# A change to a kernel

A Trainium2 kernel in Tile for eight cores. Each change is traced through the code before it is run; then its result is given, and at the end why.

## The inputs

From the reference program:

~~~python
kernel_name = 'mk_seq_preln_d1_jaxref_r8_f91847'
_drawn_inputs = setup_float32
def setup_float32(seed: int=0):
    np.random.seed(seed)
    _w = jnp.asarray
    def _L0_attn_setup():
        import jax, jax.numpy as jnp
        import numpy as np
        H = 8
        LN_EPS = 1e-05
        key = jax.random.key(0)
        ks = jax.random.split(key, 4)
        B, S, D = (4, 256, 128)
        x = jax.random.normal(ks[0], (B, S, D), dtype=jnp.float32)
        sc = 1.0 / np.sqrt(D)
        Wq = jax.random.normal(ks[1], (D, D), dtype=jnp.float32) * sc
        Wk = jax.random.normal(ks[2], (D, D), dtype=jnp.float32) * sc
        Wv = jax.random.normal(ks[3], (D, D * H), dtype=jnp.float32) * sc
        return {'x': x, 'Wq': Wq, 'bq': jnp.zeros((D,), jnp.float32), 'Wk': Wk, 'bk': jnp.zeros((D,), jnp.float32), 'Wv': Wv, 'bv': jnp.zeros((D * H,), jnp.float32), 'gamma': jnp.ones((D,), jnp.float32), 'beta': jnp.zeros((D,), jnp.float32)}
    _L0_attn_in = _L0_attn_setup()
    def _L0_ffn_setup():
        import jax, jax.numpy as jnp
        import numpy as np
        E = 8
        TOP_K = 2
        D = 128
        DFF = 4 * D
        key = jax.random.key(0)
        ks = jax.random.split(key, 6)
        b, s = (4, 128)
        x = jax.random.normal(ks[0], (b, s, D), dtype=jnp.float32)
        centroids = jax.random.normal(ks[1], (E, D), dtype=jnp.float32)
        W1 = jax.random.normal(ks[2], (E, D, DFF), dtype=jnp.float32) * (1.0 / np.sqrt(D))
        b1 = jax.random.normal(ks[3], (E, DFF), dtype=jnp.float32) * 0.01
        W2 = jax.random.normal(ks[4], (E, DFF, D), dtype=jnp.float32) * (1.0 / np.sqrt(DFF))
        b2 = jax.random.normal(ks[5], (E, D), dtype=jnp.float32) * 0.01
        return {'x': x, 'centroids': centroids, 'W1': W1, 'b1': b1, 'W2': W2, 'b2': b2}
    _L0_ffn_in = _L0_ffn_setup()
    _d = {'L0_attn_x': _L0_attn_in['x'], 'L0_attn_Wq': _L0_attn_in['Wq'], 'L0_attn_bq': _L0_attn_in['bq'], 'L0_attn_Wk': _L0_attn_in['Wk'], 'L0_attn_bk': _L0_attn_in['bk'], 'L0_attn_Wv': _L0_attn_in['Wv'], 'L0_attn_bv': _L0_attn_in['bv'], 'L0_attn_gamma': _L0_attn_in['gamma'], 'L0_attn_beta': _L0_attn_in['beta'], 'L0_ffn_centroids': _L0_ffn_in['centroids'], 'L0_ffn_W1': _L0_ffn_in['W1'], 'L0_ffn_b1': _L0_ffn_in['b1'], 'L0_ffn_W2': _L0_ffn_in['W2'], 'L0_ffn_b2': _L0_ffn_in['b2']}
    _x0 = _d['L0_attn_x']
    _d['L0_attn_x'] = jax.random.normal(jax.random.fold_in(jax.random.key(0), 1), (32, 256, 128), dtype=_x0.dtype)
    del _x0
    return _d
def setup_float32(seed=0):
    import zlib
    import numpy as np
    out = dict(_drawn_inputs(seed))
    spreads = {'L0_attn_bq': (0.0, 0.1),
     'L0_attn_bk': (0.0, 0.8),
     'L0_attn_bv': (0.0, 0.1),
     'L0_attn_gamma': (1.0, 0.2),
     'L0_attn_beta': (0.0, 0.1)}
    factors = {'L0_ffn_b1': 8.0, 'L0_ffn_b2': 8.0}
    for name, (base, spread) in spreads.items():
        noise = np.random.default_rng([zlib.crc32(name.encode()), seed]).standard_normal(out[name].shape)
        drawn = base * np.exp(spread * noise) if base else spread * noise
        out[name] = jnp.asarray(drawn.astype(out[name].dtype))
    for name, factor in factors.items():
        out[name] = (out[name] * factor).astype(out[name].dtype)
    return out
def setup_inputs():
    return {k: jnp.asarray(v).astype(jnp.bfloat16) for k, v in setup_float32(0).items()}
~~~

## The kernel

This version passes the check below. Lines that stand in the diff are not repeated here, as marked.

~~~python
# ... lines 1 to 4 stand in the diff
BF16 = mybir.dt.bfloat16
I32 = mybir.dt.int32
U32 = mybir.dt.uint32
ACT = mybir.ActivationFunctionType
ALU = mybir.AluOpType
AX = mybir.AxisListType
ENG = mybir.EngineType
EPS = 1e-5
SHIFT = 2.0
SUM_LO, SUM_HI = 2.0 ** -6, 6.0e4
CAP = 64
ALL = [list(range(8))]
def input_shard_spec():
    return {"L0_attn_x": (("core_a", "core_b", "hbm"), None, None)}
def kernel(tc, ins, outs):
    nc = tc.nc
    with (
        tc.sbuf_pool(name="const", bufs=1) as cp,
        tc.sbuf_pool(name="work", bufs=2) as wp,
        tc.psum_pool(name="psA", bufs=2) as psA,
        tc.psum_pool(name="psB", bufs=2) as psB,
        tc.psum_pool(name="psC", bufs=2) as psC,
        tc.manual_schedule(engines={ENG.Activation}),
    ):
        K(tc, ins, outs, cp, wp, psA, psB, psC).run()
class K:
    def __init__(self, tc, ins, outs, cp, wp, psA, psB, psC):
        self.tc, self.nc = tc, tc.nc
        self.ins, self.out = ins, outs[0]
        self.cp, self.wp, self.psA, self.psB, self.psC = cp, wp, psA, psB, psC
    def prologue(self):
        nc, cp, ins = self.nc, self.cp, self.ins
        x = ins["L0_attn_x"]
        self.xa = cp.tile([128, 4, 2, 128], BF16, name="xa")
        xav = x.rearrange("b (p j) d -> p b j d", j=2)
        vecs = cp.tile([128, 3], BF16, name="vecs")
# ... lines 41 to 138 stand in the diff
        cc = cp.tile([8, 128], F32, name="cc")
        nc.vector.tensor_scalar(cc[:], cen[:], ca[:, 1:2], None, op0=ALU.subtract)
        pcc = self.psC.tile([128, 8], F32, tag="c", name="pcc")
# ... lines 142 to 148 stand in the diff
        for j in range(2):
            nc.vector.bn_stats(st[:, j], self.xa[:, b, j])
            nc.vector.bn_aggr(mv[:, j], st[:, j])
        rs = wp.tile([128, 2], F32, name="rs")
# ... lines 153 to 264 stand in the diff
            nc.vector.max(m8[:, t], sg[:, t])
# ... lines 266 to 276 stand in the diff
        M = wp.tile([128, 4, 8], F16, name="M")
# ... lines 278 to 386 stand in the diff
~~~

## The check

Each version is built for the chip and then run in the instruction-level simulator with its race detector on. The run must end, and the outputs must be finite and agree with the reference within bounds. A version can fail by a data race, a semaphore race, a deadlock, NaN or inf, wrong values, a read of memory that it has not written, or a refusal by the build. The simulator fills memory that was never written with NaN and refuses most reads of bytes that still belong to an earlier tile. Tile gives a tile its slot at its first write; tiles of one tag take their slots in the order in which the code first writes them, while other ready work may be reordered; a deadlock over slots is found when the kernel is built. The race detector takes semaphore waits and drains, with what follows from them, as order. Queue order serves between TensorE's matmuls and transposes, except in the row-tile case below; on another engine it does not order a compute instruction's write after an earlier compute instruction's read, whatever the distance. It also counts as data races, when nothing orders them, two engines on one PSUM bank and 32-partition quadrant, reads included; two matmuls from different row tiles of one tiling mode into one bank and quadrant; and two Pool instructions in which different Q7 cores both read or both write the same 16 partitions, the cores being counted from each operand's start partition. A wait on an engine's compute instruction covers its earlier compute instructions. Most reads of SBUF or PSUM bytes last written under another tensor's name are refused, padding included.

## Change 1, to the kernel above

~~~diff
--- before.py
+++ after.py
@@ -1,4 +1,5 @@
 from concourse import mybir
+from concourse.libnrt import PhysicalAddress, get_dma_mask_from_physical, logical_to_physical_core_id
 from concourse.masks import make_identity
 F32 = mybir.dt.float32
 F16 = mybir.dt.float16
@@ -41,98 +42,108 @@
         self.wq = cp.tile([128, 128], BF16, name="wq")
         wk = cp.tile([128, 128], BF16, name="wk")
         wv = cp.tile([128, 1024], BF16, name="wv")
-        bvr = cp.tile([1, 1024], BF16, name="bvr")
-        nc.sync.dma_start(out=self.xa[:, 0], in_=xav[:, 0])
-        nc.scalar.dma_start(out=wk[:], in_=ins["L0_attn_Wk"][:, :])
-        nc.sync.dma_start(out=vecs[:, 0:1], in_=ins["L0_attn_gamma"][:, None])
-        nc.scalar.dma_start(out=self.xa[:, 1:4], in_=xav[:, 1:4])
-        nc.sync.dma_start(out=vecs[:, 1:2], in_=ins["L0_attn_beta"][:, None])
-        nc.gpsimd.dma_start(out=self.wq[:], in_=ins["L0_attn_Wq"][:, :])
-        nc.sync.dma_start(out=vecs[:, 2:3], in_=ins["L0_attn_bq"][:, None])
-        nc.sync.dma_start(out=wv[:], in_=ins["L0_attn_Wv"][:, :])
-        nc.gpsimd.dma_start(out=bvr[:], in_=ins["L0_attn_bv"][None, :])
-        self.xr = cp.tile([128, 2, 2, 256], BF16, name="xr")
-        xv = x.rearrange("(q b2) (h4 g a2 par) d -> q b2 h4 a2 g (par d)", q=2, g=2, h4=4, a2=16)
-        self.ov = self.out.rearrange("(r q b2) (h4 g a2 par) d -> q b2 h4 a2 r g (par d)", q=2, b2=2, g=2, h4=4, a2=16)
-        for h4 in range(4):
-            for b2 in range(2):
-                p0 = h4 * 32 + b2 * 16
-                for g in range(2):
-                    nc.sync.dma_start(out=self.xr[p0:p0 + 16, :, g], in_=xv[:, b2, h4, :, g].rearrange("q a f -> a q f"))
+        bvr = cp.tile([128, 8], BF16, name="bvr")
         cen = cp.tile([8, 128], BF16, name="cen")
         b1r = cp.tile([8, 128, 4], BF16, name="b1r")
         self.b2t = cp.tile([128, 4, 128], BF16, name="b2t")
-        nc.gpsimd.dma_start(out=cen[:], in_=ins["L0_ffn_centroids"][:, :])
-        nc.gpsimd.dma_start(out=b1r[:], in_=ins["L0_ffn_b1"].rearrange("e (p c) -> e p c", c=4))
+        self.w1 = cp.tile([128, 8, 128, 4], BF16, name="w1")
+        self.w2 = cp.tile([128, 8, 4, 128], BF16, name="w2")
+        nc.sync.dma_start(out=self.xa[:, 0], in_=xav[:, 0])
+        nc.gpsimd.dma_start(out=vecs[:, 0:1], in_=ins["L0_attn_gamma"][:, None])
+        nc.scalar.dma_start(out=wk[:], in_=ins["L0_attn_Wk"][:, :])
+        nc.gpsimd.dma_start(out=vecs[:, 1:2], in_=ins["L0_attn_beta"][:, None])
+        nc.sync.dma_start(out=self.xa[:, 1], in_=xav[:, 1])
+        nc.scalar.dma_start(out=self.wq[:], in_=ins["L0_attn_Wq"][:, :])
+        nc.sync.dma_start(out=wv[:], in_=ins["L0_attn_Wv"][:, :])
+        nc.scalar.dma_start(out=vecs[:, 2:3], in_=ins["L0_attn_bq"][:, None])
+        nc.sync.dma_start(out=self.xa[:, 2:4], in_=xav[:, 2:4])
+        nc.sync.dma_start(out=bvr[:], in_=ins["L0_attn_bv"].rearrange("(o i) -> o i", i=8))
+        nc.sync.dma_start(out=cen[:], in_=ins["L0_ffn_centroids"][:, :])
+        nc.sync.dma_start(out=b1r[:], in_=ins["L0_ffn_b1"].rearrange("e (p c) -> e p c", c=4))
+        for e in range(0, 8, 4):
+            nc.sync.dma_start(out=self.w1[:, e:e + 4], in_=ins["L0_ffn_W1"][e:e + 4].rearrange("e d (p c) -> d e p c", c=4))
+            nc.sync.dma_start(out=self.w2[:, e:e + 4], in_=ins["L0_ffn_W2"][e:e + 4].rearrange("e (p c) d -> p e c d", c=4))
         b2v = ins["L0_ffn_b2"].rearrange("(eh el) d -> el eh d", el=2)
         for el in range(2):
-            nc.gpsimd.dma_start(out=self.b2t[64 * el:64 * el + 64], in_=b2v[el].unsqueeze(0).to_broadcast([64, 4, 128]))
-        self.w1 = cp.tile([128, 8, 128, 4], BF16, name="w1")
-        self.w2 = cp.tile([128, 8, 4, 128], BF16, name="w2")
-        for e in range(0, 8, 4):
-            nc.gpsimd.dma_start(out=self.w1[:, e:e + 4], in_=ins["L0_ffn_W1"][e:e + 4].rearrange("e d (p c) -> d e p c", c=4))
-            nc.gpsimd.dma_start(out=self.w2[:, e:e + 4], in_=ins["L0_ffn_W2"][e:e + 4].rearrange("e (p c) d -> p e c d", c=4))
+            nc.sync.dma_start(out=self.b2t[64 * el:64 * el + 64], in_=b2v[el].unsqueeze(0).to_broadcast([64, 4, 128]))
+        self.idh = cp.tile([128, 128], F16, name="idh")
+        make_identity(nc, self.idh[:])
         self.mhalf = cp.tile([128, 1], F32, name="mhalf")
         nc.vector.memset(self.mhalf[:], -0.5)
         self.nshift = cp.tile([128, 1], F32, name="nshift")
         nc.vector.memset(self.nshift[:], -SHIFT)
-        self.ecol = cp.tile([128, 1], F32, name="ecol")
-        nc.vector.memset(self.ecol[:], 2.718281828459045)
+        self.wkg = cp.tile([128, 2, 4, 2, 16], BF16, name="wkg")
+        nc.vector.memset(self.wkg[:], 0.0)
+        for g in range(2):
+            nc.scalar.copy(self.wkg[:, g, :, g], wk[:].rearrange("d (h g k) -> d h g k", h=4, g=2)[:, :, g])
+        self.vecf = cp.tile([128, 3], F32, name="vecf")
+        nc.vector.tensor_copy(self.vecf[:], vecs[:])
+        ones_row = cp.tile([1, 128], F16, name="ones_row")
+        nc.vector.memset(ones_row[:], 1.0)
         self.ones = cp.tile([128, 1], F32, name="ones")
         nc.vector.memset(self.ones[:], 1.0)
-        ones_row = cp.tile([1, 128], F16, name="ones_row")
-        nc.vector.memset(ones_row[:], 1.0)
+        self.vs = cp.tile([128, 4, 2, 8, 32], F16, name="vs")
+        self.pm = cp.tile([128, 2, 2, 4, 2, 16], BF16, name="pm")
+        self.late = (wv, bvr, ones_row, cen, b1r)
+        self.qT = cp.tile([128, 4, 256], F16, name="qT")
+        self.kT = cp.tile([128, 2, 4, 256], F16, name="kT")
+        self.x1 = cp.tile([128, 2, 4, 128], F32, name="x1")
+        self.rc = cp.tile([128, 4, 16, 1], F32, name="rc")
+        self.u = cp.tile([128, 2, 4, 128], F16, name="u")
+        self.G = cp.tile([128, 2, 4, 8], F16, name="G")
+        self.posm = cp.tile([128, 2, 4, 8], F16, name="posm")
+        self.ob = cp.tile([128, 2, 4, 128], BF16, name="ob")
+        self.ug = cp.tile([128, 2, 8, 4, CAP], F16, name="ug")
+        self.ot = cp.tile([128, 2, 4, 4, 128], F16, name="ot")
+        self.Y = cp.tile([128, 2, 4, 4, 128], BF16, name="Y")
+    def consts_b(self):
+        nc, cp = self.nc, self.cp
         self.idf = cp.tile([128, 128], F32, name="idf")
-        make_identity(nc, self.idf[:])
-        self.idh = cp.tile([128, 128], F16, name="idh")
-        nc.gpsimd.tensor_copy(self.idh[:], self.idf[:])
-        idb = cp.tile([8, 8], BF16, name="idb")
-        nc.gpsimd.tensor_copy(idb[:], self.idf[0:8, 0:8])
-        self.wkg = cp.tile([128, 2, 4, 2, 16], BF16, name="wkg")
-        nc.gpsimd.memset(self.wkg[:], 0.0)
+        nc.gpsimd.tensor_copy(self.idf[:], self.idh[:])
+        self.idb = cp.tile([8, 8], BF16, name="idb")
+        nc.gpsimd.tensor_copy(self.idb[:], self.idh[0:8, 0:8])
+        nc.gpsimd.memset(self.pm[:], 0.0)
+        idv = self.idh[:].rearrange("p (h c a) -> p h c a", h=4, c=2)
         for g in range(2):
-            nc.gpsimd.tensor_copy(self.wkg[:, g, :, g], wk[:].rearrange("d (h g k) -> d h g k", h=4, g=2)[:, :, g])
-        self.vecf = cp.tile([128, 3], F32, name="vecf")
-        nc.vector.tensor_copy(self.vecf[:], vecs[:])
-        self.vs = cp.tile([128, 4, 2, 8, 32], F16, name="vs")
-        nc.gpsimd.memset(self.vs[:, 0], 1.0)
-        nc.gpsimd.memset(self.vs[:, 1:4], 1.0)
-        self.iota = cp.tile([128, CAP], F16, name="iota")
-        nc.gpsimd.iota(self.iota[:], pattern=[[1, CAP]], base=1, channel_multiplier=0, allow_small_or_imprecise_dtypes=True)
+            for b2 in range(2):
+                nc.gpsimd.tensor_copy(self.pm[:, g, b2, :, b2], idv[:, :, g])
+    def consts_c(self):
+        nc, cp = self.nc, self.cp
+        self.iota = cp.tile([128, CAP, 8], F16, name="iota")
+        nc.gpsimd.iota(self.iota[:], pattern=[[1, CAP], [0, 8]], base=1, channel_multiplier=0, allow_small_or_imprecise_dtypes=True)
         self.iota8 = cp.tile([128, 8], F32, name="iota8")
         nc.gpsimd.iota(self.iota8[:], pattern=[[1, 8]], base=0, channel_multiplier=0, allow_small_or_imprecise_dtypes=True)
         self.lstr = cp.tile([128, 128], F16, name="lstr")
         nc.gpsimd.memset(self.lstr[:], 1.0)
         nc.gpsimd.affine_select(out=self.lstr[:], in_=self.lstr[:], pattern=[[1, 128]], compare_op=ALU.is_gt,
                                 fill=0.0, base=0, channel_multiplier=-1)
-        self.late = (wv, bvr, ones_row, cen, b1r, idb)
-        self.qT = cp.tile([128, 4, 256], F16, name="qT")
-        self.kT = cp.tile([128, 2, 4, 256], F16, name="kT")
-        self.x1 = cp.tile([128, 2, 4, 128], F32, name="x1")
-        self.u = cp.tile([128, 2, 4, 128], F16, name="u")
-        self.G = cp.tile([128, 2, 4, 8], F16, name="G")
-        self.posm = cp.tile([128, 2, 4, 8], F32, name="posm")
-        self.ob = cp.tile([128, 2, 4, 128], BF16, name="ob")
-        self.stat = cp.tile([128, 3, 4], F32, name="stat")
     def vweights(self):
         nc, cp = self.nc, self.cp
         wv, bvr, ones_row, *_ = self.late
-        wvs = cp.tile([128, 128], F16, name="wvs")
+        self.ones_row = ones_row
+        idw = cp.tile([128, 128], BF16, name="idw")
+        nc.vector.tensor_copy(idw[:], self.idh[:])
+        pw = self.psC.tile([128, 128], F32, tag="c", name="pw")
+        wvv = wv[:].rearrange("d (o i) -> d o i", i=8)
+        for i in range(8):
+            nc.tensor.matmul(pw[:], lhsT=idw[:], rhs=wvv[:, :, i], start=(i == 0), stop=(i == 7))
+        self.wvs = cp.tile([128, 128], F16, name="wvs")
+        nc.scalar.copy(self.wvs[:], pw[:])
+        cvc = cp.tile([128, 1], F16, name="cvc")
         with nc.allow_low_precision("fp32 adder, fp16 result"):
-            nc.vector.tensor_reduce(wvs[:], wv[:].rearrange("d (o i) -> d o i", i=8), axis=AX.X, op=ALU.add)
-        cv = cp.tile([1, 128], F16, name="cv")
-        with nc.allow_low_precision("fp32 adder, fp16 result"):
-            nc.vector.tensor_reduce(cv[:], bvr[:].rearrange("d (o i) -> d o i", i=8), axis=AX.X, op=ALU.add)
-        self.wvs, self.cv, self.ones_row = wvs, cv, ones_row
+            nc.vector.tensor_reduce(cvc[:], bvr[:], axis=AX.X, op=ALU.add)
+        pcv = self.psC.tile([1, 128], F16, tag="c", name="pcv")
+        nc.tensor.transpose(pcv[:], cvc[:], self.idh[:])
+        self.cv = cp.tile([1, 128], F16, name="cv")
+        nc.scalar.copy(self.cv[:], pcv[:])
     def fweights(self):
         nc, cp = self.nc, self.cp
-        *_, cen, b1r, idb = self.late
-        pcen = self.psC.tile([128, 5, 8], BF16, tag="c", name="pcen")
-        nc.tensor.transpose(pcen[:, 0], cen[:], idb[:])
+        *_, cen, b1r = self.late
+        pcen = self.psC.tile([128, 4, 8], BF16, tag="c", name="pcen")
         for c in range(4):
-            nc.tensor.transpose(pcen[:, 1 + c], b1r[:, :, c], idb[:])
+            nc.tensor.transpose(pcen[:, c], b1r[:, :, c], self.idb[:])
         self.b1T = cp.tile([128, 4, 8], F32, name="b1T")
-        nc.vector.tensor_copy(self.b1T[:], pcen[:, 1:5])
+        nc.vector.tensor_copy(self.b1T[:], pcen[:])
         ca = cp.tile([8, 2], F32, name="ca")
         nc.vector.tensor_reduce(ca[:, 0:1], cen[:], axis=AX.X, op=ALU.add)
         nc.vector.tensor_scalar(ca[:, 1:2], ca[:, 0:1], 1.0 / 128, None, op0=ALU.mult)
@@ -142,7 +153,7 @@
         nc.tensor.transpose(pcc[:], cc[:], self.idf[0:8, 0:8])
         self.cenT = cp.tile([128, 8], F32, name="cenT")
         nc.vector.tensor_copy(self.cenT[:], pcc[:])
-    def ln_proj(self, b):
+    def ln(self, b):
         nc, wp = self.nc, self.wp
         st = wp.tile([128, 2, 6], F32, name="st")
         mv = wp.tile([128, 2, 2], F32, name="mv")
@@ -153,112 +164,129 @@
         nc.vector.tensor_scalar(rs[:], mv[:, :, 1], 1.0 + EPS, EPS * EPS, op0=ALU.mult, op1=ALU.add)
         nc.gpsimd.tensor_tensor(rs[:], rs[:], self.mhalf[:].to_broadcast([128, 2]), op=ALU.pow)
         xh = wp.tile([128, 2, 128], F16, name="xh")
-        eng = nc.vector
-        for j in range(2):
-            eng.tensor_scalar(xh[:, j], self.xa[:, b, j], mv[:, j, 0:1], rs[:, j:j + 1], op0=ALU.subtract, op1=ALU.mult)
+        for j in range(2):
+            nc.vector.tensor_scalar(xh[:, j], self.xa[:, b, j], mv[:, j, 0:1], rs[:, j:j + 1], op0=ALU.subtract, op1=ALU.mult)
         pt = self.psC.tile([128, 2, 128], F16, tag="c", name="pt")
         for j in range(2):
             nc.tensor.transpose(pt[:, j], xh[:, j], self.idh[:])
-        xT = wp.tile([128, 2, 128], F16, name="xT")
-        nc.vector.tensor_scalar(xT[:], pt[:], self.vecf[:, 0:1], self.vecf[:, 1:2], op0=ALU.mult, op1=ALU.add)
+        self.xT = wp.tile([128, 2, 128], F16, name="xT")
+        nc.vector.tensor_scalar(self.xT[:], pt[:], self.vecf[:, 0:1], self.vecf[:, 1:2], op0=ALU.mult, op1=ALU.add)
+        return self.xT
+    def proj_qk(self, b, xT):
+        nc = self.nc
         xTf = xT[:].rearrange("d j p -> d (j p)")
-        pq = self.psB.tile([128, 256], F32, tag="b", name="pq")
-        pk = self.psA.tile([128, 2, 256], F32, tag="a", name="pk")
-        nc.tensor.matmul(pq[:], lhsT=self.wq[:], rhs=xTf, start=True, stop=True)
+        pk = self.psC.tile([128, 2, 256], F32, tag="c", name="pk")
         for g in range(2):
             nc.tensor.matmul(pk[:, g], lhsT=self.wkg[:, g].rearrange("d h g k -> d (h g k)"), rhs=xTf, start=True, stop=True)
-        nc.vector.tensor_scalar(
-            self.qT[:, b].rearrange("k (pr j a) -> k j a pr", pr=8, j=2),
-            pq[:].rearrange("k (j a pr) -> k j a pr", j=2, a=16), self.vecf[:, 2:3], None, op0=ALU.add)
+        pq = self.psC.tile([128, 256], F32, tag="c", name="pq")
+        nc.tensor.matmul(pq[:], lhsT=self.wq[:], rhs=xTf, start=True, stop=True)
         if b < 2:
             nc.scalar.copy(self.kT[:, :, b], pk[:])
         else:
             nc.vector.tensor_copy(self.kT[:, :, b], pk[:])
-        if b == 0:
-            self.vweights()
+        nc.vector.tensor_scalar(
+            self.qT[:, b].rearrange("k (pr j a) -> k j a pr", pr=8, j=2),
+            pq[:].rearrange("k (j a pr) -> k j a pr", j=2, a=16), self.vecf[:, 2:3], None, op0=ALU.add)
+    def proj_v(self, b, xT):
+        nc = self.nc
         pv = self.psC.tile([128, 2, 128], F32, tag="c", name="pvp")
         for j in range(2):
             nc.tensor.matmul(pv[:, j], lhsT=xT[:, j], rhs=self.wvs[:], start=True, stop=False)
             nc.tensor.matmul(pv[:, j], lhsT=self.ones_row[:], rhs=self.cv[:], start=False, stop=True)
+        nc.gpsimd.memset(self.vs[:, b, :, :, 16:32], 1.0)
         nc.vector.tensor_copy(self.vs[:, b, :, :, 0:16], pv[:].rearrange("t j (h k) -> t j h k", h=8))
-    def probs(self, b, g, true_max):
-        nc, wp = self.nc, self.wp
-        pT = wp.tile([128, 4, 2, 256], F16, name="pT")
-        for hp in range(2):
-            ps = self.psA.tile([128, 2, 2, 256], F32, tag="a", name="ps")
-            for j in range(2):
-                for hh in range(2):
-                    h = 2 * hp + hh
-                    k = self.kT[32 * h:32 * h + 32, g, b]
-                    q = self.qT[32 * h:32 * h + 32, b]
-                    if not true_max:
-                        nc.tensor.matmul(ps[:, hh, j], lhsT=k[:, j * 128:(j + 1) * 128], rhs=q, start=True, stop=True)
-                    else:
-                        nc.tensor.matmul(ps[:, hh, j], lhsT=q[:, j * 128:(j + 1) * 128], rhs=k, start=True, stop=True)
-            if not true_max:
-                nc.scalar.activation(pT[:, 2 * hp:2 * hp + 2], ps[:], ACT.Exp, bias=self.nshift[:], scale=0.25)
-                continue
-            mx = wp.tile([128, 2, 2], F32, name="mx")
-            nc.vector.tensor_reduce(mx[:], ps[:], axis=AX.X, op=ALU.max)
-            nc.vector.tensor_scalar(mx[:], mx[:], -0.25, None, op0=ALU.mult)
-            p = wp.tile([128, 2, 2, 256], F16, name="p")
-            pp = self.psC.tile([128, 2, 2, 2, 128], F16, tag="c", name="pp")
+    def scores(self, b, g, hp, true_max=False):
+        nc = self.nc
+        ps = self.psA.tile([128, 2, 2, 256], F32, tag="a", name="ps")
+        for j in range(2):
             for hh in range(2):
-                for s in range(2):
-                    nc.scalar.activation(p[:, hh, s], ps[:, hh, s], ACT.Exp, bias=mx[:, hh, s:s + 1], scale=0.25)
-                    for j in range(2):
-                        nc.tensor.transpose(pp[:, hh, j, s], p[:, hh, s, j * 128:(j + 1) * 128], self.idh[:])
-            nc.vector.tensor_copy(pT[:, 2 * hp:2 * hp + 2], pp[:].rearrange("t h j s c -> t h j (s c)"))
+                h = 2 * hp + hh
+                k = self.kT[32 * h:32 * h + 32, g, b]
+                q = self.qT[32 * h:32 * h + 32, b]
+                if not true_max:
+                    nc.tensor.matmul(ps[:, hh, j], lhsT=k[:, j * 128:(j + 1) * 128], rhs=q, start=True, stop=True)
+                else:
+                    nc.tensor.matmul(ps[:, hh, j], lhsT=q[:, j * 128:(j + 1) * 128], rhs=k, start=True, stop=True)
+        return ps
+    def probs(self, ps, true_max=False):
+        nc, wp = self.nc, self.wp
+        pT = wp.tile([128, 2, 2, 256], F16, name="pT", bufs=3)
+        if not true_max:
+            nc.scalar.activation(pT[:], ps[:], ACT.Exp, bias=self.nshift[:], scale=0.25)
+            return pT
+        mx = wp.tile([128, 2, 2], F32, name="mx")
+        nc.vector.tensor_reduce(mx[:], ps[:], axis=AX.X, op=ALU.max)
+        nc.vector.tensor_scalar(mx[:], mx[:], -0.25, None, op0=ALU.mult)
+        p = wp.tile([128, 2, 2, 256], F16, name="p")
+        pp = self.psC.tile([128, 2, 2, 2, 128], F16, tag="c", name="pp")
+        for hh in range(2):
+            for s in range(2):
+                nc.scalar.activation(p[:, hh, s], ps[:, hh, s], ACT.Exp, bias=mx[:, hh, s:s + 1], scale=0.25)
+                for j in range(2):
+                    nc.tensor.transpose(pp[:, hh, j, s], p[:, hh, s, j * 128:(j + 1) * 128], self.idh[:])
+        nc.vector.tensor_copy(pT[:], pp[:].rearrange("t h j s c -> t h j (s c)"))
         return pT
-    def attn(self, q, g, true_max=False):
-        nc, wp = self.nc, self.wp
-        po = self.psB.tile([128, 2, 256], F32, tag="b", name="po")
+    def new_po(self):
+        return self.psB.tile([128, 2, 256], F32, tag="b", name="po")
+    def pv(self, po, pT, b, g, hp):
+        nc = self.nc
+        for j in range(2):
+            for hh in range(2):
+                h = 2 * hp + hh
+                nc.tensor.matmul(po[32 * h:32 * h + 32, b % 2], lhsT=self.vs[:, b, j, 2 * h + g], rhs=pT[:, hh, j],
+                                 start=(j == 0), stop=(j == 1))
+    def post(self, po, q, g):
+        nc, wp = self.nc, self.wp
+        px = self.psC.tile([128, 256], F32, tag="c", name="pxr")
         for b2 in range(2):
-            b = 2 * q + b2
-            pT = self.probs(b, g, true_max)
-            for hp in range(2):
-                for j in range(2):
-                    for hh in range(2):
-                        h = 2 * hp + hh
-                        nc.tensor.matmul(po[32 * h:32 * h + 32, b2], lhsT=self.vs[:, b, j, 2 * h + g], rhs=pT[:, h, j],
-                                         start=(j == 0), stop=(j == 1))
+            nc.tensor.matmul(px[:], lhsT=self.pm[:, g, b2].rearrange("p h c a -> p (h c a)"),
+                             rhs=self.xa[:, 2 * q + b2].rearrange("p j d -> p (j d)"), start=(b2 == 0), stop=(b2 == 1))
         at = wp.tile([128, 16, 32], F32, name="at")
         nc.vector.transpose(at[:].rearrange("p s k -> p (s k)"), po[:].rearrange("p b2 (s a) -> p s b2 a", s=16))
-        sums = at[:, :, 16]
-        if not true_max:
-            nc.vector.tensor_reduce(self.stat[:, 0, 2 * q + g:2 * q + g + 1], sums, axis=AX.X, op=ALU.min)
-            nc.vector.tensor_reduce(self.stat[:, 1, 2 * q + g:2 * q + g + 1], sums, axis=AX.X, op=ALU.max)
-        rc = wp.tile([128, 16, 1], F32, name="rc")
-        nc.vector.reciprocal(rc[:], at[:, :, 16:17])
+        rc = self.rc[:, 2 * q + g]
+        nc.vector.reciprocal(rc, at[:, :, 16:17])
         an = wp.tile([128, 16, 16], F32, name="an")
-        nc.vector.tensor_tensor(an[:], at[:, :, 0:16], rc[:].to_broadcast([128, 16, 16]), op=ALU.mult)
-        nc.gpsimd.tensor_tensor(self.x1[:, q, 2 * g:2 * g + 2].rearrange("p par d -> p (par d)"),
-                                an[:].rearrange("p s k -> p (s k)"), self.xr[:, q, g], op=ALU.add)
-    def route(self, q):
+        nc.vector.tensor_tensor(an[:], at[:, :, 0:16], rc.to_broadcast([128, 16, 16]), op=ALU.mult)
+        nc.vector.tensor_tensor(self.x1[:, q, 2 * g:2 * g + 2].rearrange("p par d -> p (par d)"),
+                                an[:].rearrange("p s k -> p (s k)"), px[:], op=ALU.add)
+    def attn_true_max(self, q, g):
+        po = self.new_po()
+        for b2 in range(2):
+            for hp in range(2):
+                b = 2 * q + b2
+                self.pv(po, self.probs(self.scores(b, g, hp, True), True), b, g, hp)
+        self.post(po, q, g)
+    def route_a(self, q, g):
         nc, wp = self.nc, self.wp
         x1 = self.x1[:, q]
-        px = self.psC.tile([128, 4, 128], F32, tag="c", name="px")
-        xt = wp.tile([128, 4, 128], F32, name="xt")
-        st = wp.tile([128, 4, 6], F32, name="st2")
-        mv = wp.tile([128, 4, 2], F32, name="mv2")
-        for t in range(4):
-            nc.tensor.transpose(px[:, t], x1[:, t], self.idf[:])
-            nc.vector.bn_stats(st[:, t], x1[:, t])
-            nc.vector.bn_aggr(mv[:, t], st[:, t])
-        rs = wp.tile([128, 4], F32, name="rs2")
-        nc.vector.tensor_scalar(rs[:], mv[:, :, 1], EPS, None, op0=ALU.add)
-        nc.gpsimd.tensor_tensor(rs[:], rs[:], self.mhalf[:].to_broadcast([128, 4]), op=ALU.pow)
-        nc.vector.tensor_copy(xt[:], px[:])
+        if g == 0:
+            self.r_st = wp.tile([128, 4, 6], F32, name="st2")
+            self.r_mv = wp.tile([128, 4, 2], F32, name="mv2")
+            self.r_rs = wp.tile([128, 4], F32, name="rs2")
+            self.r_xt = wp.tile([128, 4, 128], F32, name="xt")
+        px = self.psC.tile([128, 2, 128], F32, tag="c", name="px")
+        for i in range(2):
+            t = 2 * g + i
+            nc.vector.bn_stats(self.r_st[:, t], x1[:, t])
+            nc.vector.bn_aggr(self.r_mv[:, t], self.r_st[:, t])
+            nc.tensor.transpose(px[:, i], x1[:, t], self.idf[:])
+        s = slice(2 * g, 2 * g + 2)
+        nc.vector.tensor_scalar(self.r_rs[:, s], self.r_mv[:, s, 1], EPS, None, op0=ALU.add)
+        nc.gpsimd.tensor_tensor(self.r_rs[:, s], self.r_rs[:, s], self.mhalf[:].to_broadcast([128, 2]), op=ALU.pow)
+        nc.vector.tensor_copy(self.r_xt[:, s], px[:])
+        for t in (2 * g, 2 * g + 1):
+            nc.gpsimd.tensor_scalar(self.u[:, q, t], x1[:, t], self.r_mv[:, t, 0:1], self.r_rs[:, t:t + 1], op0=ALU.subtract, op1=ALU.mult)
+    def route_b(self, q):
+        nc, wp = self.nc, self.wp
+        rs, xt = self.r_rs, self.r_xt
         pl = self.psC.tile([128, 4, 8], F32, tag="c", name="pl")
         for t in range(4):
             nc.tensor.matmul(pl[:, t], lhsT=xt[:, t], rhs=self.cenT[:], start=True, stop=True)
         sg = wp.tile([128, 4, 8], F32, name="sg")
-        nc.vector.scalar_tensor_tensor(sg[:], pl[:], -1.0, rs[:].unsqueeze(2).to_broadcast([128, 4, 8]), op0=ALU.mult, op1=ALU.mult)
-        nc.gpsimd.tensor_tensor(sg[:], self.ecol[:].unsqueeze(2).to_broadcast([128, 4, 8]), sg[:], op=ALU.pow)
+        nc.vector.tensor_tensor(sg[:], pl[:], rs[:].unsqueeze(2).to_broadcast([128, 4, 8]), op=ALU.mult)
+        nc.scalar.activation(sg[:], sg[:], ACT.Exp, scale=-1.0)
         nc.vector.tensor_scalar(sg[:], sg[:], 1.0, None, op0=ALU.add)
         nc.vector.reciprocal(sg[:], sg[:])
-        for t in range(4):
-            nc.gpsimd.tensor_scalar(self.u[:, q, t], x1[:, t], mv[:, t, 0:1], rs[:, t:t + 1], op0=ALU.subtract, op1=ALU.mult)
         m8 = wp.tile([128, 4, 8], F32, name="m8")
         i8 = wp.tile([128, 4, 8], U32, name="i8")
         for t in range(4):
@@ -266,11 +294,6 @@
             nc.vector.max_index(i8[:, t], m8[:, t], sg[:, t])
         ix = wp.tile([128, 2, 4], F32, name="ix")
         nc.vector.tensor_copy(ix[:].rearrange("p k t -> p t k"), i8[:, :, 0:2])
-        den = wp.tile([128, 4], F32, name="den")
-        nc.vector.tensor_tensor(den[:], m8[:, :, 0], m8[:, :, 1], op=ALU.add)
-        nc.vector.reciprocal(den[:], den[:])
-        w = wp.tile([128, 2, 4], F32, name="w")
-        nc.vector.tensor_tensor(w[:].rearrange("p k t -> p t k"), m8[:, :, 0:2], den[:].unsqueeze(2).to_broadcast([128, 4, 2]), op=ALU.mult)
         oh = wp.tile([128, 2, 4, 8], F32, name="oh")
         nc.vector.tensor_tensor(oh[:].rearrange("p k t e -> p (k t) e"), ix[:].rearrange("p k t -> p (k t)").unsqueeze(2).to_broadcast([128, 8, 8]),
                                 self.iota8[:].unsqueeze(1).to_broadcast([128, 8, 8]), op=ALU.is_equal)
@@ -278,109 +301,197 @@
         nc.vector.tensor_tensor(M[:], oh[:, 0], oh[:, 1], op=ALU.add)
         pr = self.psC.tile([128, 32], F32, tag="c", name="pr")
         nc.tensor.matmul(pr[:], lhsT=self.lstr[:], rhs=M[:].rearrange("p t e -> p (t e)"), start=True, stop=True)
+        den = wp.tile([128, 4], F32, name="den")
+        nc.vector.tensor_tensor(den[:], m8[:, :, 0], m8[:, :, 1], op=ALU.add)
+        nc.vector.reciprocal(den[:], den[:])
+        w = wp.tile([128, 2, 4], F32, name="w")
+        nc.vector.tensor_tensor(w[:].rearrange("p k t -> p t k"), m8[:, :, 0:2], den[:].unsqueeze(2).to_broadcast([128, 4, 2]), op=ALU.mult)
+        nc.vector.scalar_tensor_tensor(self.posm[:, q].rearrange("p t e -> p (t e)"), pr[:], 1.0, M[:].rearrange("p t e -> p (t e)"), op0=ALU.add, op1=ALU.mult)
         nc.vector.tensor_tensor(oh[:].rearrange("p k t e -> p (k t) e"), oh[:].rearrange("p k t e -> p (k t) e"),
                                 w[:].rearrange("p k t -> p (k t)").unsqueeze(2).to_broadcast([128, 8, 8]), op=ALU.mult)
         nc.vector.tensor_tensor(self.G[:, q], oh[:, 0], oh[:, 1], op=ALU.add)
-        posm = self.posm[:, q].rearrange("p t e -> p (t e)")
-        nc.vector.scalar_tensor_tensor(posm, pr[:], 1.0, M[:].rearrange("p t e -> p (t e)"), op0=ALU.add, op1=ALU.mult)
-        nc.vector.tensor_reduce(self.stat[:, 2, q:q + 1], posm, axis=AX.X, op=ALU.max)
-    def moe(self, q, rnd, dst):
-        nc, wp = self.nc, self.wp
-        ug = wp.tile([128, 8, 4, CAP], F16, name="ug")
-        ot = wp.tile([128, 4, 4, 128], F16, name="ot")
+    def dispatch(self, q, rnd=0, act=False):
+        nc, wp = self.nc, self.wp
         pos = self.posm[:, q]
         if rnd:
-            p2 = wp.tile([128, 4, 8], F32, name="p2")
+            p2 = wp.tile([128, 4, 8], F16, name="p2")
             nc.vector.tensor_scalar(p2[:], pos, float(-CAP * rnd), None, op0=ALU.add)
             pos = p2[:]
+        copy = nc.scalar.copy if act else nc.vector.tensor_copy
         for t in range(4):
-            oh = wp.tile([128, 8, CAP], F16, name="ohd", bufs=4)
-            nc.vector.tensor_tensor(oh[:], self.iota[:].unsqueeze(1).to_broadcast([128, 8, CAP]),
-                                    pos[:, t].unsqueeze(2).to_broadcast([128, 8, CAP]), op=ALU.is_equal)
-            pu = self.psC.tile([128, 8, CAP], F32, tag="c", name="pu")
-            nc.tensor.matmul(pu[:].rearrange("p e c -> p (e c)"), lhsT=self.u[:, q, t], rhs=oh[:].rearrange("p e c -> p (e c)"), start=True, stop=True)
-            nc.vector.tensor_copy(ug[:, :, t], pu[:])
-            og = wp.tile([128, 8, CAP], F16, name="og", bufs=4)
-            nc.gpsimd.tensor_tensor(og[:], oh[:], self.G[:, q, t].unsqueeze(2).to_broadcast([128, 8, CAP]), op=ALU.mult)
+            oh = wp.tile([128, CAP, 8], F16, name="ohd", bufs=4)
+            nc.vector.tensor_tensor(oh[:], self.iota[:], pos[:, t].unsqueeze(1).to_broadcast([128, CAP, 8]), op=ALU.is_equal)
+            pu = self.psC.tile([128, CAP, 8], F32, tag="c", name="pu")
+            nc.tensor.matmul(pu[:].rearrange("p c e -> p (c e)"), lhsT=self.u[:, q, t], rhs=oh[:].rearrange("p c e -> p (c e)"), start=True, stop=True)
+            copy(self.ug[:, q, :, t], pu[:].rearrange("p c e -> p e c"))
+            og = wp.tile([128, CAP, 8], F16, name="og", bufs=4)
+            eng = nc.gpsimd if q == 0 else nc.vector
+            eng.tensor_tensor(og[:], oh[:], self.G[:, q, t].unsqueeze(1).to_broadcast([128, CAP, 8]), op=ALU.mult)
             po = self.psC.tile([128, 4, 128], F16, tag="c", name="pot")
             for eh in range(4):
-                nc.tensor.transpose(po[:, eh], og[:, 2 * eh:2 * eh + 2].rearrange("p e c -> p (e c)"), self.idh[:])
-            nc.vector.tensor_copy(ot[:, t], po[:])
-        Y = wp.tile([128, 4, 4, 128], BF16, name="Y")
-        for eh in range(4):
-            hs = wp.tile([128, 2, 4, 4 * CAP], BF16, name="hs")
-            for el in range(2):
-                e = 2 * eh + el
-                ph = self.psA.tile([128, 4, 4 * CAP], F32, tag="a", name="ph")
-                for c in range(4):
-                    nc.tensor.matmul(ph[:, c], lhsT=self.w1[:, e, :, c], rhs=ug[:, e].rearrange("d t c -> d (t c)"), start=True, stop=True)
-                    nc.scalar.activation(hs[:, el, c], ph[:, c], ACT.Gelu, bias=self.b1T[:, c, e:e + 1])
-            py = self.psB.tile([128, 4, 128], F32, tag="b", name="py")
-            for t in range(4):
-                for c in range(4):
-                    for el in range(2):
-                        nc.tensor.matmul(py[64 * el:64 * el + 64, t], lhsT=hs[:, el, c, t * CAP:(t + 1) * CAP],
-                                         rhs=self.w2[:, 2 * eh + el, c], start=(c == 0), stop=(c == 3))
-            nc.vector.tensor_tensor(Y[:, eh], py[:], self.b2t[:, eh].unsqueeze(1).to_broadcast([128, 4, 128]), op=ALU.add)
-        pc = self.psB.tile([128, 4, 128], F32, tag="b", name="pc")
+                nc.tensor.transpose(po[:, eh], og[:, :, 2 * eh:2 * eh + 2].rearrange("p c e -> p e c"), self.idh[:])
+            copy(self.ot[:, q, t], po[:])
+    def ffn1(self, q, e, hs):
+        nc = self.nc
+        ph = self.psA.tile([128, 4, 4 * CAP], F32, tag="a", name="ph")
+        for c in range(4):
+            nc.tensor.matmul(ph[:, c], lhsT=self.w1[:, e, :, c], rhs=self.ug[:, q, e].rearrange("d t c -> d (t c)"), start=True, stop=True)
+        for c in range(4):
+            nc.scalar.activation(hs[:, e % 2, c], ph[:, c], ACT.Gelu, bias=self.b1T[:, c, e:e + 1])
+    def ffn2(self, q, eh, hs):
+        nc = self.nc
+        py = self.psB.tile([128, 4, 128], F32, tag="b", name="py")
+        for t in range(4):
+            for c in range(4):
+                for el in range(2):
+                    nc.tensor.matmul(py[64 * el:64 * el + 64, t], lhsT=hs[:, el, c, t * CAP:(t + 1) * CAP],
+                                     rhs=self.w2[:, 2 * eh + el, c], start=(c == 0), stop=(c == 3))
+        nc.vector.tensor_tensor(self.Y[:, q, eh], py[:], self.b2t[:, eh].unsqueeze(1).to_broadcast([128, 4, 128]), op=ALU.add)
+    def new_hs(self):
+        return self.wp.tile([128, 2, 4, 4 * CAP], BF16, name="hs")
+    def combine(self, q, dst):
+        nc = self.nc
+        pc = self.psC.tile([128, 4, 128], F32, tag="c", name="pc")
         for t in range(4):
             for eh in range(4):
-                nc.tensor.matmul(pc[:, t], lhsT=ot[:, t, eh], rhs=Y[:, eh, t], start=(eh == 0), stop=(eh == 3))
+                nc.tensor.matmul(pc[:, t], lhsT=self.ot[:, q, t, eh], rhs=self.Y[:, q, eh, t], start=(eh == 0), stop=(eh == 3))
         nc.vector.tensor_tensor(dst, pc[:], self.x1[:, q], op=ALU.add)
+    def moe(self, q, rnd, dst):
+        self.dispatch(q, rnd)
+        for eh in range(4):
+            hs = self.new_hs()
+            self.ffn1(q, 2 * eh, hs)
+            self.ffn1(q, 2 * eh + 1, hs)
+            self.ffn2(q, eh, hs)
+        self.combine(q, dst)
     def flag(self):
         nc, wp = self.nc, self.wp
         a = wp.tile([128, 3], F32, name="fa")
-        nc.vector.tensor_reduce(a[:, 0:1], self.stat[:, 0], axis=AX.X, op=ALU.min)
-        nc.vector.tensor_reduce(a[:, 1:2], self.stat[:, 1], axis=AX.X, op=ALU.max)
-        nc.vector.tensor_reduce(a[:, 2:3], self.stat[:, 2, 0:2], axis=AX.X, op=ALU.max)
-        nc.vector.tensor_scalar(a[:, 0:1], a[:, 0:1], SUM_LO, None, op0=ALU.is_ge)
-        nc.vector.tensor_scalar(a[:, 1:2], a[:, 1:2], SUM_HI, None, op0=ALU.is_le)
+        nc.vector.tensor_reduce(a[:, 0:1], self.rc[:].rearrange("p q s o -> p (q s o)"), axis=AX.X, op=ALU.max)
+        nc.vector.tensor_reduce(a[:, 1:2], self.rc[:].rearrange("p q s o -> p (q s o)"), axis=AX.X, op=ALU.min)
+        nc.vector.tensor_reduce(a[:, 2:3], self.posm[:].rearrange("p q t e -> p (q t e)"), axis=AX.X, op=ALU.max)
+        nc.vector.tensor_scalar(a[:, 0:1], a[:, 0:1], 1.0 / SUM_LO, None, op0=ALU.is_le)
+        nc.vector.tensor_scalar(a[:, 1:2], a[:, 1:2], 1.0 / SUM_HI, None, op0=ALU.is_ge)
         nc.vector.tensor_scalar(a[:, 2:3], a[:, 2:3], float(CAP), None, op0=ALU.is_le)
         pf = self.psC.tile([1, 3], F32, tag="c", name="pf")
         nc.tensor.matmul(pf[:], lhsT=self.ones[:], rhs=a[:], start=True, stop=True)
         fs = wp.tile([1, 1], F32, name="fs")
         nc.vector.tensor_reduce(fs[:], pf[:], axis=AX.X, op=ALU.add)
-        fi = self.cp.tile([1, 1], I32, name="fi")
-        nc.vector.tensor_scalar(fi[:], fs[:], 383.5, None, op0=ALU.is_lt)
-        return nc.values_load(fi[0:1, 0:1], min_val=0, max_val=1)
-    def send(self, q):
+        self.fi = self.cp.tile([1, 1], I32, name="fi")
+        nc.vector.tensor_scalar(self.fi[:], fs[:], 383.5, None, op0=ALU.is_lt)
+    def fallback(self):
         nc, tc = self.nc, self.tc
-        every = self.cp.tile([128, 8, 4, 128], BF16, name=f"every{q}")
-        with tc.collective(replica_groups=ALL, shared_outs=[every[:]], sems=1) as cc:
-            (recv,) = cc.sems
-            inc = cc.remote_dma_broadcast_einops(every[:], self.ob[:, q], remote_sem=recv, repeat="R p t f -> S p R t f")
-            cc.wait_inc(recv, inc, acquire=[every[:]])
-        for h4 in range(4):
-            for b2 in range(2):
-                p0 = h4 * 32 + b2 * 16
-                for g in range(2):
-                    eng = nc.scalar if (b2 and q) else nc.sync
-                    eng.dma_start(out=self.ov[q, b2, h4, :, :, g], in_=every[p0:p0 + 16, :, 2 * g:2 * g + 2].rearrange("a r par f -> a r (par f)"))
-    def run(self):
-        tc = self.tc
-        self.prologue()
-        self.ln_proj(0)
-        self.ln_proj(1)
-        self.attn(0, 0)
-        self.ln_proj(2)
-        self.attn(0, 1)
-        self.ln_proj(3)
-        self.attn(1, 0)
-        self.fweights()
-        self.route(0)
-        self.attn(1, 1)
-        self.route(1)
-        self.moe(0, 0, self.ob[:, 0])
-        bad = self.flag()
+        bad = nc.values_load(self.fi[0:1, 0:1], min_val=0, max_val=1)
         with tc.If(bad > 0):
             for q in range(2):
                 for g in range(2):
-                    self.attn(q, g, true_max=True)
+                    self.attn_true_max(q, g)
             for q in range(2):
-                self.route(q)
-            self.moe(0, 1, self.x1[:, 0])
+                for g in range(2):
+                    self.route_a(q, g)
+                self.route_b(q)
+            for q in range(2):
+                self.moe(q, 1, self.x1[:, q])
             self.moe(0, 0, self.ob[:, 0])
-            self.moe(1, 1, self.x1[:, 1])
-        self.send(0)
-        self.moe(1, 0, self.ob[:, 1])
-        self.send(1)
+            self.dispatch(1)
+            for e in range(2):
+                self.ffn1(1, e, self.hs10)
+    def send(self, cc, q, buf):
+        nc, tc = self.nc, self.tc
+        bv = buf.rearrange("r b2 (h4 g a2 par) d -> r h4 b2 a2 g (par d)", h4=4, g=2, a2=16)
+        ov = self.out.rearrange("(r q b2) t d -> q r b2 (t d)", q=2, b2=2)
+        sem = cc.sems[q]
+        phys = logical_to_physical_core_id
+        for arm in tc.SwitchCoreId([ENG.Pool, ENG.SP], n=512):
+            r = arm.logical % 8
+            cores = [phys(arm.logical - r + i, arm.node_id_4) for i in range(8)]
+            root = PhysicalAddress.from_phys(cores[0])
+            masks = [get_dma_mask_from_physical(c, cores[0]) for c in cores]
+            cc.remote_dma(bv[r], self.ob[:, q], remote_sem=sem, pid=root.pnc, routing_id=root.rid, dma_engine_mask=masks[r])
+            if r == 0:
+                cc.wait_inc(sem, sum(bin(m).count("1") for m in masks), acquire=[buf[:]])
+                for k in range(2):
+                    nc.sync.dma_start(out=ov[q, 4 * k:4 * k + 4], in_=buf[4 * k:4 * k + 4].rearrange("r b t d -> r b (t d)"))
+    def run(self):
+        nc, tc = self.nc, self.tc
+        self.prologue()
+        xT = {0: self.ln(0)}
+        self.proj_qk(0, xT[0])
+        units = [(b, g, hp) for b in (0, 1) for g in (0, 1) for hp in (0, 1)]
+        units += [(b, g, hp) for g in (0, 1) for b in (2, 3) for hp in (0, 1)]
+        po = {}
+        ps = self.scores(*units[0])
+        xT[1] = self.ln(1)
+        self.vweights()
+        self.proj_v(0, xT[0])
+        for i, (b, g, hp) in enumerate(units):
+            if i + 1 < len(units):
+                ps_next = self.scores(*units[i + 1])
+            pT = self.probs(ps)
+            q = b // 2
+            if (q, g) not in po:
+                po[q, g] = self.new_po()
+            self.pv(po[q, g], pT, b, g, hp)
+            ps = ps_next
+            if i == 0:
+                self.consts_b()
+                self.proj_qk(1, xT[1])
+                self.proj_v(1, xT[1])
+            if i == 1:
+                xT[2] = self.ln(2)
+            if i == 2:
+                self.consts_c()
+                self.proj_qk(2, xT[2])
+                self.proj_v(2, xT[2])
+                xT[3] = self.ln(3)
+            if i == 4:
+                self.proj_qk(3, xT[3])
+                self.proj_v(3, xT[3])
+            if i == 5:
+                self.post(po[0, 0], 0, 0)
+                self.fweights()
+            if i == 6:
+                self.route_a(0, 0)
+            if i == 7:
+                self.post(po[0, 1], 0, 1)
+                self.route_a(0, 1)
+                self.route_b_pending = True
+            if i == 9:
+                self.route_b(0)
+            if i == 11:
+                self.post(po[1, 0], 1, 0)
+                self.route_a(1, 0)
+        self.dispatch(0, act=True)
+        self.post(po[1, 1], 1, 1)
+        self.route_a(1, 1)
+        self.route_b(1)
+        self.flag()
+        jobs = [(q, eh) for q in range(2) for eh in range(4)]
+        hs = {0: self.new_hs()}
+        self.ffn1(0, 0, hs[0])
+        self.ffn1(0, 1, hs[0])
+        bufs = [nc.dram_tensor(f"gath{q}", [8, 2, 256, 128], BF16) for q in range(2)]
+        for n, (q, eh) in enumerate(jobs):
+            if n == 0:
+                self.dispatch(1)
+            if n == 3:
+                self.hs10 = self.cp.tile([128, 2, 4, 4 * CAP], BF16, name="hs10")
+                hs[4] = self.hs10
+                self.ffn1(1, 0, hs[4])
+                self.ffn2(0, 3, hs[3])
+                self.ffn1(1, 1, hs[4])
+                self.combine(0, self.ob[:, 0])
+                self.fallback()
+                self.ccm = tc.collective(replica_groups=ALL, shared_outs=[b[:] for b in bufs], sems=2)
+                cc = self.ccm.__enter__()
+                self.send(cc, 0, bufs[0])
+                continue
+            if n + 1 < len(jobs):
+                q2, eh2 = jobs[n + 1]
+                hs[n + 1] = self.new_hs()
+                self.ffn1(q2, 2 * eh2, hs[n + 1])
+                self.ffn1(q2, 2 * eh2 + 1, hs[n + 1])
+            self.ffn2(q, eh, hs[n])
+        self.combine(1, self.ob[:, 1])
+        self.send(cc, 1, bufs[1])
+        self.ccm.__exit__(None, None, None)
~~~

### Trace

1. Hunks in order.
   - Imports: adds `PhysicalAddress`, `get_dma_mask_from_physical` and `logical_to_physical_core_id`.
   - Prologue: DMAs are requeued, `bvr` becomes [128, 8], and `xr`, `stat` and `ecol` go. `rc`, `pm`, `ug`, `ot` and `Y` become constants. `posm` becomes F16, and `iota` becomes [128, 64, 8].
   - `vweights`: sums by eight identity matmuls (`pw`) and a transpose (`pcv`).
   - `fweights`: `pcen` shrinks to four slots.
   - `ln_proj` splits into `ln`, `proj_qk` and `proj_v`; `pk` and `pq` move to tag "c".
   - `probs` and `attn` split into `scores`, `probs`, `pv` and `post`. The residual now comes from a `pm` matmul.
   - `route` splits into `route_a` and `route_b`; the sigmoid uses ScalarE Exp.
   - `moe` splits, with the expert index innermost in dispatch.
   - `flag` reads `rc` and `posm`. `send` gathers to one root through DRAM. `run` is a software pipeline.

2. Does the `pm` matmul give the old residual? `pm[:, g, b2, :, b2]` receives `idv[:, :, g]`, so output row (h, b2, a) selects xa row 32h + 16g + a. `xav` has token = 2p + j, so that row holds tokens (h, g, a, j). The old `xr` row `p0 = h4 * 32 + b2 * 16` plus a2 held exactly (h4, g, a2, par). The other c half stays zero from `nc.gpsimd.memset(self.pm[:], 0.0)`. Both b2 matmuls accumulate under `start=(b2 == 0)`. One 1 and otherwise zeros make the sum exact in fp32.

3. PSUM space: `ps` is 2·2·256·4 = 4096 bytes, two banks, twice, so four. Tags "b" and "c" take two each, eight in all. `pk`, `pu` and `pc` are 2048 bytes, and `pp` is 1024·2 = 2048, so none spills its bank.

4. Can slots deadlock, with Activation held to code order?
   - Tag "a": before the loop `ps` is unit 0. Trip 0 writes unit 1, then reads unit 0. Trip 7 writes unit 8 and reads 7. Trip 15 writes none. At most two are live.
   - Tag "b": `po[0,0]` opens at i=0 and `po[0,1]` at i=2. They are read by `post` at i=5 and i=7. `po[1,0]` opens at i=8 and is read at i=11; `po[1,1]` opens at i=12. At most two are live.
   - Tag "c": `pk` and `pq` are both read before the next tile, and every other pair closes likewise.
   Code order is therefore itself a feasible schedule.

5. SBUF rotation: `xT` has two slots. xT[2] is first written at i=1, after `proj_v(0, xT[0])` before the loop; xT[3] comes at i=2, after `proj_v(1, xT[1])` at i=0. `route_a(1, 0)` rebinds `r_rs` and `r_xt` at i=11, after `route_b(0)` at i=9. For `hs`, n=0 makes hs[1], then `ffn2(0,0)` releases hs[0]; n=1 takes that slot. hs[4] is `hs10`, outside the rotation, so it holds no slot that the fallback's `new_hs` needs.

6. Is each operand made before use? Scores for b=1 are emitted at i=3, after `proj_qk(1)` at i=0. b=2 is emitted at i=7 against i=2, and b=3 at i=9 against i=4. `idb` and `idf` are written at i=0 and used by `fweights` at i=5. `iota8` and `lstr` come at i=2, before `route_b(0)`. All 32 columns of `vs` are filled: 16:32 by Pool, 0:16 by VectorE. The twelve places left unprinted around `cc`, `bn_stats` and `M` keep their names.

7. Bank conflicts: in `scores` hh selects the bank and each bank sees one row tile, because both j use the same h. In `pv` the heads write different quadrants, and each group for b%2 closes before the other columns of that quadrant start. The Trainium skill's PSUM page says `first_mm` clears bits, not data, so finished columns survive. A reused slot waits for its reader under Tile. `pv` in `proj_v` keeps its K=128 then K=1 pair within one accumulation.

8. Values. `wvv[:, :, i]` summed over i equals the former reduction. `bvr` in rows of eight reduces to [128, 1], and the transpose gives [1, 128]. `posm` in F16 holds integers up to 128, which are exact, as is the p2 shift by 64. `oh` is now (c, e), and `ug` is filled through `"p c e -> p e c"`. The transpose of `og[:, :, 2 * eh:2 * eh + 2]` as (e, c) gives row 64·el + c, which matches `py[64 * el:64 * el + 64, t]`.

9. Is that `og` operand legal? It is [128, 2, 64] with steps 1 and 8, and it cannot be flattened into one free dim. The SBUF page permits step/count pairs after dim 0. Whether the builder's transpose insists on two dims is not shown, so a small risk remains.

10. Sigmoid: exp(-l) replaces e^(-l) by pow. Normalised x1 against a centroid of norm near 11 gives logits with a deviation near 11, so exp stays finite in fp32. The reciprocal is unchanged. VectorE reads one PSUM tensor in each of `sg`, `posm` and the x1 add.

11. Flag: `rc <= 1/SUM_LO` equals sum >= SUM_LO, and `rc >= 1/SUM_HI` equals sum <= SUM_HI. Both are read after `post(1,1)` and `route_b(1)`. On the bad path x1 is rebuilt, round 1 is added for both q, then `ob[:, 0]`, `dispatch(1)` and `hs10` are redone. These are exactly what was computed before the branch and is used after it.

12. Send. Partition p = (h4, b2, a2) with free (g, par, d) matches the element order of `bv[r]`, `r h4 b2 a2 g (par d)`. Each core writes its own r slice, so writes do not overlap. Semaphore `cc.sems[q]` is separate per q. The root waits for the sum of popcounts of all eight masks, itself included; a wait for every increment has only one way of being met. `acquire=[buf[:]]` orders the DRAM reads. No core waits for `cc.sems[q]` before it sends, so these waits form no cycle.

13. Two points remain on send. The destination has five dims and the source three, equal only in element count. Also, only r == 0 writes `out`, where every core wrote it before. Neither the acceptance of the shapes nor which core's output is compared is shown.

14. Weighing: slots, order, banks, indices and counts all close. The riskiest new access is the root's read of `gath`, closed by `cc.wait_inc(sem, sum(...), acquire=[buf[:]])`. What could still fail is a builder refusal over the shapes of steps 9 and 13, or a check of outputs on the other cores. Nothing printed establishes either, so the forecast is a pass.

Verdict before the run: it passes the check (chance of passing: 66 in 100).

### Result

The version was refused by the build.

~~~text
AssertionError: matmul: the stationary operand (lhsT) lowers to [[512, 128], [1, 2], [8, 64]], which must be a [K, M] pattern with exactly one free dimension (got 3 dims including the partition dim); slice or rearrange lhsT so its free dims merge (the compiler back end: "RHS AP can only have one free dimension")
~~~

## Trying a fix

Step 9 found it: `og[:, :, 2 * eh:2 * eh + 2]` in `dispatch` is the lhsT, with `[512, 128]` the partitions, `[1, 2]` the experts and `[8, 64]` the `CAP` columns. Storing `og` expert-major makes (e, c) one run of 128; only `og` needs this.

~~~diff
--- before.py
+++ after.py
@@ -325,10 +325,10 @@
             nc.tensor.matmul(pu[:].rearrange("p c e -> p (c e)"), lhsT=self.u[:, q, t], rhs=oh[:].rearrange("p c e -> p (c e)"), start=True, stop=True)
             copy(self.ug[:, q, :, t], pu[:].rearrange("p c e -> p e c"))
-            og = wp.tile([128, CAP, 8], F16, name="og", bufs=4)
+            og = wp.tile([128, 8, CAP], F16, name="og", bufs=4)
             eng = nc.gpsimd if q == 0 else nc.vector
-            eng.tensor_tensor(og[:], oh[:], self.G[:, q, t].unsqueeze(1).to_broadcast([128, CAP, 8]), op=ALU.mult)
+            eng.tensor_tensor(og[:].rearrange("p e c -> p c e"), oh[:], self.G[:, q, t].unsqueeze(1).to_broadcast([128, CAP, 8]), op=ALU.mult)
             po = self.psC.tile([128, 4, 128], F16, tag="c", name="pot")
             for eh in range(4):
-                nc.tensor.transpose(po[:, eh], og[:, :, 2 * eh:2 * eh + 2].rearrange("p c e -> p e c"), self.idh[:])
+                nc.tensor.transpose(po[:, eh], og[:, 2 * eh:2 * eh + 2].rearrange("p e c -> p (e c)"), self.idh[:])
             copy(self.ot[:, q, t], po[:])
     def ffn1(self, q, e, hs):
~~~

The two expert rows are now adjacent, 64 elements each, so the transpose operand is [128, 128] with one free dim, and its rows keep the order 64·el + c. The multiply writes every element of `og` through a permuted output, and the tile keeps its 1024 bytes per partition. The build stopped before `send`, so its five-dim destination against a three-dim source, and the gather to one root, may still fail. Chance of passing: 60 in 100.

The patched version passed the check.

The run confirms that the build accepts the new `og` operand, and that `send`, which the patch leaves alone, passes as written; nothing was run on a chip. The patch cures the fault for the check and adds no order. It gives up the expert-innermost layout for `og` alone, whose multiply now writes with a step of 64 elements; `oh`, `iota` and `pu` keep it. No other printed place needs mending.

## Why change 1 failed

The rule comes from the message: a transpose's data operand is the stationary operand, and its free dims must merge into one. Two dims of more than one element merge only if the outer step equals the inner step times the inner count. With c innermost that asks for 8 · 64, or 512, where the expert step is 1. Before the change, `og` kept the experts outermost, which protected this transpose.

On a chip. The build refuses this version, so no program exists and nothing reaches a chip.

The trace in hindsight. Step 9 reached the operand, wrote its steps 1 and 8, and noted that it cannot be flattened, then left it as "a small risk" because the builder's rule was not shown. It did not treat the operand as a stationary one. The change's own lines pointed the other way: every other printed stationary operand with several free dims is merged, as in `lhsT=self.pm[:, g, b2].rearrange("p h c a -> p (h c a)")`, and the removed transpose used `"p e c -> p (e c)"`. The new line drops the parentheses. Step 14's pass gave this too little weight.

Step 6's "twelve places left unprinted" is a false count: the listing marks six omissions, and each mark says that its lines stand in the diff. Step 13's doubts about the `send` shapes and the single writing core also apply to the patched version, which leaves `send` as it was and passed.

To carry over. When a change reorders a tile's free dims or slices them anew, work out the steps and counts of each stationary operand taken from it: the lhsT of a matmul and the data operand of a transpose. Outside DoubleRow, its free dims of more than one element must merge into one, with each outer step equal to the next inner step times the inner count.
